# A change to a kernel

A Trainium2 kernel in raw Bass. Each change is traced through the code before it is run; then its result is given, and at the end why.

## The inputs

From the reference program:

~~~python
kernel_name = 'mk_adaln_d2_jaxref_r8_0a8568'
~~~

The reference program's inputs, by name, type and shape:

~~~text
L0_attn_x: float32 [8, 512, 128]
L0_attn_ddlerp_w: float32 [128, 128]
L0_attn_mix_r: float32 [128]
L0_attn_mix_k: float32 [128]
L0_attn_mix_v: float32 [128]
L0_attn_mix_g: float32 [128]
L0_attn_mix_w: float32 [128]
L0_attn_r_w: float32 [128, 128]
L0_attn_k_w: float32 [128, 128]
L0_attn_v_w: float32 [128, 128]
L0_attn_g_w: float32 [128, 128]
L0_attn_w_w: float32 [128, 128]
L0_attn_out_w: float32 [128, 128]
L0_attn_gn_weight: float32 [128]
L0_attn_gn_bias: float32 [128]
L0_ffn_ln_scale: float32 [128]
L0_ffn_ln_bias: float32 [128]
L0_ffn_gate_w: float32 [8, 128]
L0_ffn_Wg: float32 [8, 128, 256]
L0_ffn_Wu: float32 [8, 128, 256]
L0_ffn_Wd: float32 [8, 256, 128]
L0_ffn_sWg: float32 [128, 256]
L0_ffn_sWu: float32 [128, 256]
L0_ffn_sWd: float32 [256, 128]
L0_c: float32 [8, 128]
L0_wmod: float32 [128, 768]
L1_attn_pos_emb: float32 [1024, 128]
L1_attn_global_memory: float32 [1, 64, 128]
L1_attn_conv_w: float32 [128, 128, 4]
L1_attn_conv_b: float32 [128]
L1_attn_gate_w: float32 [256, 128]
L1_attn_gate_b: float32 [128]
L1_attn_out_w: float32 [128, 128]
L1_attn_out_b: float32 [128]
L1_ffn_Wgate: float32 [128, 8]
L1_ffn_bgate: float32 [8]
L1_ffn_W1: float32 [8, 128, 256]
L1_ffn_b1: float32 [8, 256]
L1_ffn_W2: float32 [8, 128, 256]
L1_ffn_b2: float32 [8, 256]
L1_ffn_Wg: float32 [8, 256, 256]
L1_ffn_bg: float32 [8, 256]
L1_ffn_Wl: float32 [8, 256, 256]
L1_ffn_bl: float32 [8, 256]
L1_ffn_W3: float32 [8, 256, 128]
L1_ffn_b3: float32 [8, 128]
L1_c: float32 [8, 128]
L1_wmod: float32 [128, 768]
~~~

## The kernel

This version passes the check below. Parts that the changes do not touch are left out, as marked.

~~~python
from contextlib import ExitStack
import concourse.bass as bass
from concourse import mybir
F32 = mybir.dt.float32
I32 = mybir.dt.int32
U32 = mybir.dt.uint32
ALU = mybir.AluOpType
ACT = mybir.ActivationFunctionType
AX = mybir.AxisListType.X
P = 128
NB, T = 8, 512
NT = T // P
H, DH = 16, 8
E, F = 8, 256
FC = F // P
WIN = 64
G = 64
HG = 4
NHG = H // HG
CAP = NB * T + P
MAXB = 2 * NB * T // P + E
YPAD = 2 * NB * T
ROW = P + 2
HB = 4
PASSES = MAXB // (2 * HB)
L1 = PASSES * 2 * HB
LN_EPS, GN_EPS, ROUTE_EPS = 1e-5, 0.00064, 1e-5
DECAY = 0.5 * 0.6065306597126334
RSQRT_MAGIC = 0x5F3759DF
(V_MIXR, V_MIXK, V_MIXV, V_MIXG, V_MIXW, V_GNW, V_GNB, V_LNS, V_LNB, V_CONVB, V_GATEB, V_B1) = range(12)
NV = V_B1
C_ID, C_CEN, C_AVG, C_ONE, C_TRI, C_HEAD, C_IOTA = 0, P, 2 * P, 3 * P, 4 * P, 5 * P, 5 * P + H
C_BASE = C_IOTA + E
C_DST = C_BASE + E
C_BLK = C_DST + 2 * NT
NC = C_BLK + MAXB
W_DD, W_R, W_K, W_V, W_G, W_W, W_O = range(7)
M_GA, M_SB, M_CB, M_GB = range(4)
def build(nc, io):
    nc.disable_value_cache = True
    with ExitStack() as ctx:
        def sb(name, shape, dt=F32):
            return ctx.enter_context(nc.sbuf_tensor(name, shape, dt))
        def sem(name):
            return ctx.enter_context(nc.semaphore(name))
        bank = [ctx.enter_context(nc.psum_tensor(f"bank{i}", [P, 512], F32)) for i in range(8)]
# ... lines 47 to 80 left out
        X = x[:, :, :]
# ... lines 82 to 94 left out
        lgT = [rows[:, 3:5, :], w0d_rows[:, 0:2, :]]
        oT = w0d_rows[:, 2, :]
        xhf = w0d_rows[:, 3, :].rearrange("p (t d) -> p t d", t=NT)
        h2T1 = rows[:, 8, :]
# ... lines 99 to 104 left out
        region = sb("region", [P, H, T])
# ... lines 106 to 126 left out
        bT = rows[:, 8:10, :].rearrange("p a (c n) -> p (a c) n", c=2)
        bO = rows[:, 10:12, :].rearrange("p a (c n) -> p (a c) n", c=2)
        bG = region[:, 0:2, :].rearrange("p a (c n) -> p (a c) n", c=2)
        bYs = tuple(r.rearrange("p h (k d) -> p h k d", k=HB) for r in (region[:, 2:4, :], hh[:, :, :]))
# ... lines 131 to 170 left out
        M_NAMES = "ld00 ld01 ld10 ld11 sc00 sc01 sc10 sc11 tin xT up s z tz zT dn s2 g o to oT out yb y".split()
# ... lines 172 to 174 left out
            def __missing__(self, name):
                assert name in names, name
                self[name] = sem(name)
                return self[name]
        S = Semaphores()
        R_STEPS = (19, 18)
        ROUTE_BANK = (6, 2)
        block = ctx.enter_context(nc.Block())
        def bc(ap, n, axis):
            ap = ap.unsqueeze(axis)
            shape = list(ap.shape)
            shape[axis] = n
            return ap.to_broadcast(shape)
# ... lines 188 to 204 left out
        SCAT = 2 * NT * 16
        TAB_STEPS, Q_STEPS, MOD_STEPS = 17, 12, 6
        SCALE = float(DH) ** -0.5
        NU = NT * 2 * NHG
# ... lines 209 to 212 left out
        def score_bank(u):
            return (0, 1, 7)[u % NU % 3]
        def steps(b, u):
            return b * total_steps + STEP_OF[u] if u >= 0 else (b - 1) * total_steps + STEP_OF[u + NU]
# ... lines 217 to 224 left out
        def passes(eng, l, body):
            with eng.Fori(0, PASSES // 2) as i:
                body(i * 2 + l * PASSES, i, 0, False)
                body(i * 2 + (l * PASSES + 1), i, 1, False)
            body((l + 1) * PASSES - 1, PASSES // 2, 0, True)
        def experts_of(engine, l, g):
            n = (g - l * PASSES) * 2 * HB
            ap = tab[0:1, 1, n:n + 2 * HB] if isinstance(n, int) else tab[0:1, 1, bass.ds(n, 2 * HB)]
            return nc.values_load_multi_w_load_instructions(ap, engines=[engine], min_val=0, max_val=E - 1,
                                                             skip_runtime_bounds_check_because="the table's second row is the expert's number cut at E - 1")[1]
        def uses(l, i, p):
            return i + l * ((PASSES + 1) // 2 - p)
        def blk(ap, l, g, h, k):
            n = (g - l * PASSES) * 2 * HB + h * HB + k
            return ap[:, n:n + 1] if isinstance(n, int) else ap[:, bass.ds(n, 1)]
        TICKS = 2 * DH
# ... lines 241 to 251 left out
        def settled(eng):
            eng.sem_inc(S["settled"], 1)
        def pad_rows(eng, engine, e0):
            rows_ = nc.values_load_multi_w_load_instructions(padrow[0:1, e0:e0 + E // 2], engines=[engine], min_val=0,
                                                             max_val=(E - 1) * CAP + NB * T)[1]
            for e in range(e0, e0 + E // 2):
                eng.dma_start(io["slots"][bass.ds(rows_[e - e0], P), :], io["padrows"][e * P:(e + 1) * P, :]).then_inc(S["pad"], 16)
# ... lines 259 to 268 left out
            def load_mods(l, b):
                sp.dma_start(mrow[:, :, :].rearrange("p k d -> p (k d)"),
                             io["mods"][l, bass.ds(b, 1), :].squeeze(0).partition_broadcast(P)).then_inc(S["load_m"], 16)
# ... lines 272 to 283 left out
                def load_next(g, i, p):
                    for h in range(2):
                        sp.wait_ge(S[f"m_sc{p}{h}"], uses(l, i, p) * 16 * HB)
                        settled(sp)
                        load_half(g, p, h)
# ... lines 289 to 297 left out
            def all_scattered(l):
                for p in range(2):
                    for h in range(2):
                        sp.wait_ge(S[f"m_sc{p}{h}"], uses(l + 1, 0, p) * 16 * HB)
            def one(ap, b):
                return ap[b:b + 1] if isinstance(b, int) else ap[bass.ds(b, 1)]
            def load_a(b):
                sp.dma_start(xa, one(xsrc, b).squeeze(0)).then_inc(S["load_a"], 16)
            def front(b, p):
                pass
# ... lines 308 to 334 left out
            def load_front(b):
                sp.dma_start(xf, one(xres, b).squeeze(0)).then_inc(S["load_f"], 16)
                sp.dma_start(yin, one(yres, b).squeeze(0)).then_inc(S["load_f"], 16)
                sp.dma_start(mgb, one(io["mods"][0, :, M_GB * P:(M_GB + 1) * P], b).squeeze(0).partition_broadcast(P)).then_inc(S["load_f"], 16)
            def store_front(b):
                sp.wait_ge(S["c_x0"], b * 3 + 3)
                settled(sp)
                sp.dma_start(one(xres, b).squeeze(0), xf).then_inc(S["st_xf"], 16)
                sp.wait_ge(S["st_xf"], b * 16 + 16)
                settled(sp)
            def front(b, p):
                load_front(b)
                store_front(b)
# ... lines 348 to 378 left out
        def _(v):
            V = nc.vector
# ... lines 381 to 391 left out
                def link(ins, wait=True):
                    n[0] += 1
                    ins.then_inc(s, 1)
                    if wait:
                        v.wait_ge(s, b * R_STEPS[layer] + n[0])
# ... lines 397 to 433 left out
                def link(ins):
                    n[0] += 1
                    ins.then_inc(s, 1)
                    v.wait_ge(s, (b + layer * NB) * Q_STEPS + n[0])
# ... lines 438 to 452 left out
            def start_counts():
                V.tensor_copy(base[:, 0, :], consts[:, C_BASE:C_BASE + E]).then_inc(S["prep_q"], 1)
                V.tensor_copy(dcur[:, :, :].rearrange("p k t -> p (k t)"), consts[:, C_DST:C_DST + 2 * NT]).then_inc(S["prep_q"], 1)
# ... lines 456 to 458 left out
                def link(ins):
                    n[0] += 1
                    ins.then_inc(s, 1)
                    v.wait_ge(s, layer * TAB_STEPS + n[0])
# ... lines 463 to 483 left out
            def experts(l):
                def m(x):
                    return S["m_" + x]
# ... lines 487 to 497 left out
                def second(h):
                    v.wait_ge(S["load_bias"], 32)
                    for k in range(HB + 1):
                        n = g * 2 * HB + h * HB + k
                        if k < HB:
                            v.wait_ge(m("dn"), n - L1 + 1)
                            V.tensor_tensor(bS[:, k, :], bank[k][:, :], bgl[:, bass.ds(ex_of[h][k], 1), :].squeeze(1), ALU.add).then_inc(m("s2"), 1)
                        if k:
                            v.wait_ge(m("g"), n)
                            V.tensor_tensor(bO[:, k - 1, :], bG[:, k - 1, :], bS[:, k - 1, F:2 * F], ALU.mult).then_inc(m("o"), 1)
                def last(h):
                    for k in range(HB):
                        n = g * 2 * HB + h * HB + k
                        v.wait_ge(m("out"), g * 2 * HB + (h + 1) * HB)
                        V.tensor_tensor(bYb[:, k, :], bank[7][:, k * P:(k + 1) * P], b3[:, bass.ds(ex_of[h][k], 1), :].squeeze(1), ALU.add).then_inc(m("yb"), 1)
# ... lines 513 to 533 left out
                passes(v, l, body)
            def add_experts(b, sem_, X, gate, yin=yin):
                y = yin[:, :, 0, :]
                V.tensor_tensor(y, y, yin[:, :, 1, :], ALU.add).then_inc(S[sem_], 1)
                v.wait_ge(S[sem_], 3 * b + 1)
                V.tensor_tensor(y, y, bc(gate, NT, 1), ALU.mult).then_inc(S[sem_], 1)
                v.wait_ge(S[sem_], 3 * b + 2)
                V.tensor_tensor(X, X, y, ALU.add).then_inc(S[sem_], 1)
                v.wait_ge(S[sem_], 3 * b + 3)
# ... lines 543 to 582 left out
            def stats_first(b):
                v.wait_ge(S["load_a"], 16 * b + 16)
                ln_stats(xa, "ln1_st", b, statsf, mvf)
            hs, h = hT[:, 0:T], hT[:, 1:T + 1]
            def shift(b):
                v.wait_ge(S["a_hT"], b + 1)
                V.tensor_tensor(dT, h, hs, ALU.subtract).then_inc(S["a_d"], 1)
# ... lines 590 to 599 left out
            def lerp_rv(b, p):
                v.wait_ge(S["a_B"], b + 1)
                V.scalar_tensor_tensor(out=xvs[p], in0=bT_, scalar=vecs[:, V_MIXV:V_MIXV + 1], in1=aT_,
                                       op0=ALU.mult, op1=ALU.add).then_inc(S["a_xv"], 1)
                V.scalar_tensor_tensor(out=xrs[p], in0=bT_, scalar=vecs[:, V_MIXR:V_MIXR + 1], in1=aT_,
                                       op0=ALU.mult, op1=ALU.add).then_inc(S["a_xr"], 1)
            def gate(b, p):
                v.wait_ge(S["a_tg"], b + 1)
                V.scalar_tensor_tensor(out=gss[p], in0=tg, scalar=1.0, in1=bank[2][:, :], op0=ALU.add,
                                       op1=ALU.mult).then_inc(S["a_gs"], 1)
            def keyed(b, p, j):
                v.wait_ge(S["a_vrep"], b * DH + j + 1)
                V.tensor_tensor(kv[:, j % 2, :], kSs[p], bank[3][:, :], ALU.mult).then_inc(S["a_kv"], 1)
            def scan(b, p, j, first):
                v.wait_ge(S["a_kv"], b * DH + j + 1)
                if j >= 2 or not first:
                    v.wait_ge(S["a_pr"], b * DH + j - 1)
                V.tensor_tensor_scan(out=st[:, j % 2, :], data0=decs[p], data1=kv[:, j % 2, :], initial=0.0,
                                     op0=ALU.mult, op1=ALU.add).then_inc(S["a_scan"], 1)
            def head_norm(b, part):
                n = [8 * part]
                def link(ins):
                    n[0] += 1
                    ins.then_inc(S["a_gn"], 1)
                    v.wait_ge(S["a_gn"], b * 16 + n[0])
# ... lines 625 to 640 left out
            def residual(b):
                v.wait_ge(S["load_b0"], 32 * b + 32)
                v.wait_ge(S["a_proj"], b + 1)
                V.tensor_tensor(Xf, Xf, bank[6][:, :], ALU.add).then_inc(S["a_x"], 1)
                v.wait_ge(S["a_x"], b + 1)
                ln_stats(X, "ln2_st", b)
# ... lines 647 to 654 left out
            def shared_product(b, c):
                v.wait_ge(S["b_su"], b * FC + c + 1)
                V.tensor_tensor(a_sb[:, c, :], s_sb[:, c, :], bank[(1, 5)[c]][:, :], ALU.mult).then_inc(S["b_a"], 1)
            def add_shared(b):
                v.wait_ge(S["load_d"], 32 * b + 32)
                v.wait_ge(S["b_y"], b + 1)
                V.tensor_tensor(acc, bank[6][:, :].rearrange("p (t d) -> p t d", t=NT), bc(mgd, NT, 1),
                                ALU.mult).then_inc(S["b_x"], 1)
                v.wait_ge(S["b_x"], 2 * b + 1)
                V.tensor_tensor(xd, xd, acc, ALU.add).then_inc(S["b_x"], 1)
            def front(b, p):
                stats_first(b)
                shift(b)
                lerp(b)
                lerp_rv(b, p)
                gate(b, p)
            def step(i, p, units, prev, nxt, prev2):
                a, b, c, q = i + 1, i - 1, i - 2, 1 - p
                for t in range(TICKS):
# ... lines 674 to 681 left out
                    if nxt:
# ... lines 683 to 690 left out
                        if t == 14:
                            gate(a, q)
                    if prev2:
                        if t == 1:
# ... lines 695 to 717 left out
            def add_front(b, p):
                v.wait_ge(S["load_f"], 48 * b + 48)
                add_experts(b, "c_x0", xf, mgb)
            def stats_front(b, p):
                ln_stats(xf, "ln1_st", b + NB, statsf, mvf)
            def positions(b, p):
                v.wait_ge(S["c_hT"], b + 1)
                V.tensor_tensor(xTs[p], xTs[p], posT[:, :], ALU.add).then_inc(S["c_xT"], 1)
            def global_keys(b, p, hg):
                hs = slice(hg * HG, (hg + 1) * HG)
                v.wait_ge(S["c_comp"], b + 1)
                V.tensor_tensor(gm[p][:, hs, :], bc(gtT[:, :], HG, 1), bc(headmask[:, hs], 2 * G, 2), ALU.mult).then_inc(S["c_gm"], 1)
# ... lines 730 to 759 left out
            def mix(b, p):
# ... lines 761 to 764 left out
                v.wait_ge(S["c_mix"], b + 1)
                V.scalar_tensor_tensor(out=oT, in0=eT, scalar=0.5, in1=lgT[p][:, 0, :], op0=ALU.mult,
                                       op1=ALU.add).then_inc(S["c_oT"], 1)
            def residual(b, p):
                v.wait_ge(S["load_k"], 32 * b + 32)
                v.wait_ge(S["c_proj"], b + 1)
                V.tensor_tensor(Xf, Xf, bank[2][:, :], ALU.add).then_inc(S["c_x"], 1)
                v.wait_ge(S["c_x"], b + 1)
                ln_stats(X, "ln2_st", b + NB)
            def modulate(b, p):
                v.wait_ge(S["c_xh2"], 4 * b + 4)
                v.wait_ge(S["pay_free"], NB + b + 1)
                V.tensor_tensor(h2, xh[:, :, :], bc(mrow[:, M_CB, :], NT, 1), ALU.mult).then_inc(S["c_h2"], 1)
                v.wait_ge(S["c_h2"], 2 * b + 1)
                V.tensor_tensor(h2, h2, bc(mrow[:, M_SB, :], NT, 1), ALU.add).then_inc(S["c_h2"], 1)
            def front(b, p):
                add_front(b, p)
                stats_front(b, p)
                positions(b, p)
                for hg in range(NHG):
                    global_keys(b, p, hg)
# ... lines 786 to 831 left out
        def _(p):
            G_ = nc.gpsimd
# ... lines 834 to 840 left out
            def normalise(s_xh, b, xh=xh, x=x, mv=mv, rstd=rstd):
                for t in range(NT):
                    if t == 0:
                        settled(p)
                    G_.tensor_scalar(xh[:, t, :], x[:, t, :], mv[:, t, 0:1], rstd[:, t:t + 1], ALU.subtract,
                                     ALU.mult).then_inc(S[s_xh], 1)
# ... lines 847 to 856 left out
            def scattered(l, b):
                p.wait_ge(S["scattered"], (b + l * NB) * SCAT + SCAT)
                p.sem_inc(S["pay_free"], 1)
# ... lines 860 to 870 left out
            def norm_first(b):
                ln_scale("ln1_st", "ln1_rs", b, vepsf, mvf, rstdf)
                normalise("a_xh1", b, xha, xa, mvf, rstdf)
            def decay(b, p_):
                p.wait_ge(S["a_tz"], b + 1)
                settled(p)
                G_.tensor_scalar(decs[p_], decs[p_], 1.0, DECAY, ALU.add, ALU.mult).then_inc(S["a_dec"], 1)
            def received(b, j, first):
                p.wait_ge(S["a_scan"], b * DH + j + 1)
                p.wait_ge(S["a_rS"], b * DH + j + 1)
                if j >= 2 or not first:
                    p.wait_ge(S["a_acc"], b * DH + j - 1)
                G_.tensor_tensor(pr[:, j % 2, :], st[:, j % 2, :], rS[:, j % 2, :], ALU.mult).then_inc(S["a_pr"], 1)
            def front(b, p_):
                norm_first(b)
                decay(b, p_)
# ... lines 887 to 914 left out
            def norm_front(b, q):
                ln_scale("ln1_st", "ln1_rs", b + NB, vepsf, mvf, rstdf)
                normalise("c_xh1", b, xhf, xf, mvf, rstdf)
            def local_keys(b, q, half):
                p.wait_ge(S["c_xT"], b + 1)
                settled(p)
                for h in range(H):
                    G_.tensor_scalar(xm[half][:, h, :], xTs[q][:, half * 2 * P:(half + 1) * 2 * P], headmask[:, h:h + 1], None,
                                     ALU.mult).then_inc(S["c_xm"], 1)
            def gated_out(b):
                p.wait_ge(S["load_k"], 32 * b + 32)
                G_.tensor_tensor(owg[:, :], wo1[:, :], mrow[:, M_GA, :], ALU.mult).then_inc(S["c_owg"], 1)
                G_.tensor_tensor(obg[:, :], outb[:, :], mrow[0:1, M_GA, :], ALU.mult).then_inc(S["c_owg"], 1)
            def difference(b, q):
                p.wait_ge(S["c_nev"], b * NT + NT)
                G_.tensor_tensor(dT, lgT[q][:, 1, :], lgT[q][:, 0, :], ALU.subtract).then_inc(S["c_dl"], 1)
            def front(b, q):
                norm_front(b, q)
                local_keys(b, q, 0)
# ... lines 934 to 939 left out
                        p.wait_ge(S["c_S"], i * NU)
                    local_keys(i, q, 1)
                if prev:
                    gated_out(b)
                    difference(b, q_)
                if nxt:
                    p.wait_ge(S["c_S"], i * NU + NU // 2)
                    local_keys(i + 1, q_, 0)
                if prev:
                    ln_scale("ln2_st", "ln2_rs", b + NB)
                    normalise("c_xh2", b)
                    scatter(1, b, 0)
                    scatter(1, b, 1)
                    scattered(1, b)
            attention_rows(p, front, step)
            results(1)
        @block.scalar
        def _(a):
            A = nc.scalar
            a.wait_ge(S["load_w"], 16 * len(loads))
            for l in range(2):
                A.activation(siluc[:, l, :], cT[:, l, :], ACT.Silu).then_inc(S["silu_c"], 1)
            a.wait_ge(S["small_ev"], 4)
            a.wait_ge(S["prep_v"], 30)
            def vec(i):
                return vecs[:, i:i + 1]
            def col(l, k, b):
                return modT[:, l, k, b:b + 1] if isinstance(b, int) else modT[:, l, k, bass.ds(b, 1)]
            def second_copy(l, b):
                a.wait_ge(S["a_h2" if l == 0 else "c_h2"], 2 * b + 2)
                A.activation(pay[:, 1, :, 0:P], h2, ACT.Copy).then_inc(S["copied"], 1)
            def modulate_first(b):
                a.wait_ge(S["a_tr"], b + 1)
                A.activation(hT[:, 1:T + 1], bank[0][:, :], ACT.Identity, scale=col(0, 1, b), bias=col(0, 0, b)).then_inc(S["a_hT"], 1)
            def decide(b):
                a.wait_ge(S["a_dd"], b + 1)
                A.activation(tT, bank[1][:, :], ACT.Tanh).then_inc(S["a_t1"], 1)
                a.wait_ge(S["a_t1"], b + 1)
                A.activation(tT, tT, ACT.Tanh, scale=0.5).then_inc(S["a_t2"], 1)
            def key(b, p):
                a.wait_ge(S["a_k"], b + 1)
                A.activation(kSs[p], bank[0][:, :], ACT.Copy).then_inc(S["a_kS"], 1)
            def decay(b, p):
                a.wait_ge(S["a_z"], b + 1)
                A.activation(decs[p], bank[1][:, :], ACT.Tanh, scale=0.5).then_inc(S["a_tz"], 1)
            def gate_tanh(b):
                a.wait_ge(S["a_g"], b + 1)
                A.activation(tg, bank[2][:, :], ACT.Tanh, scale=0.5).then_inc(S["a_tg"], 1)
            def reception(b, j, first):
                a.wait_ge(S["a_rrep"], b * DH + j + 1)
                if j >= 2 or not first:
                    a.wait_ge(S["a_pr"], b * DH + j - 1)
                A.activation(rS[:, j % 2, :], bank[4][:, :], ACT.Copy).then_inc(S["a_rS"], 1)
            def squares(b):
                a.wait_ge(S["a_acc"], (b + 1) * DH)
                A.activation(accS, bank[7][:, :], ACT.Copy).then_inc(S["a_sq"], 1)
                A.activation(sq, bank[7][:, :], ACT.Square).then_inc(S["a_sq"], 1)
            def front(b, p):
                modulate_first(b)
                decide(b)
                key(b, p)
                decay(b, p)
                gate_tanh(b)
            def step(i, p, units, prev, nxt, prev2):
                n, b, c, q = i + 1, i - 1, i - 2, 1 - p
                for t in range(TICKS):
                    if prev and t == 0:
                        squares(b)
                    if units and t % 2 == 0:
                        reception(i, t // 2, not prev)
                    if nxt:
                        if t == 5:
                            modulate_first(n)
                        if t == 7:
                            decide(n)
                        if t == 10:
                            key(n, q)
                        if t == 11:
                            decay(n, q)
                        if t == 13:
                            gate_tanh(n)
                    if prev2:
                        if t == 1:
                            a.wait_ge(S["r_sorted"], c + 1)
                            A.activation(ex[:, :, :], ex[:, :, :], ACT.Exp).then_inc(S["r_exp"], 1)
                            for k in range(FC):
                                a.wait_ge(S["b_uv"], c * FC + k + 1)
                                A.activation(s_sb[:, k, :], bank[(0, 2)[k]][:, :], ACT.Silu).then_inc(S["b_su"], 1)
                    if prev:
                        if t == 7:
                            a.wait_ge(S["a_onT"], b + 1)
                            A.activation(y1, bank[5][:, :], ACT.Identity, scale=gnv[:, 0:1], bias=gnv[:, 1:2]).then_inc(S["a_y1"], 1)
                        if t == 14:
                            second_copy(0, b)
                            a.wait_ge(S["a_h2p"], b + 1)
                            A.activation(h2T, bank[5][:, :], ACT.Copy).then_inc(S["a_h2T"], 1)
            recurrent_rows(a, front, step)
            def experts(l):
                def m(x):
                    return S["m_" + x]
                def num(h, k):
                    return g * 2 * HB + h * HB + k
                def inputs_T(h):
                    a.wait_ge(m("tin"), 2 * g + h + 1)
                    A.activation(bxT[:, h % 2, :], bank[4][:, :], ACT.Copy).then_inc(m("xT"), 1)
                def turned(h, k, s_in, s_out):
                    a.wait_ge(m(s_in), num(h, k) + 1 - (L1 if s_in == "to" else 0))
                    A.activation(bT[:, k, :], bank[5 + k % 2][:, 0:2 * P], ACT.Copy).then_inc(m(s_out), 1)
                def gate(h, k):
                    if l == 0:
                        a.wait_ge(m("up"), num(h, k) + 1)
                        A.activation(bG[:, k, :], bank[k][:, 0:F], ACT.Silu).then_inc(m("g"), 1)
                    else:
                        a.wait_ge(m("s2"), num(h, k) - L1 + 1)
                        A.activation(bG[:, k, :], bS[:, k, 0:F], ACT.Silu).then_inc(m("g"), 1)
                def weigh(h, k):
                    if l == 0:
                        a.wait_ge(m("out"), num(h, HB - 1) + 1)
                    else:
                        a.wait_ge(m("yb"), num(h, k) - L1 + 2)
                    src = bank[7][:, k * P:(k + 1) * P] if l == 0 else bYb[:, k, :]
                    A.activation(bY[:, h, k, :], src, ACT.Copy, scale=xin[:, h, k, P:P + 1]).then_inc(m("y"), 1)
                if l == 0:
                    a.sem_inc(m("y"), 1)
                def gates(*hk):
                    for h, k in hk:
                        gate(h, k)
                def weighs(h):
                    for k in range(HB):
                        weigh(h, k)
                def z_T(*hk):
                    for h, k in hk:
                        turned(h, k, "tz", "zT")
                def body(g_, i_, p, last):
                    nonlocal g, xin, bY
                    g, xin, bY = g_, xins[p], bYs[p]
                    if l == 0:
                        gates((0, 0), (0, 1), (0, 2), (0, 3))
                        inputs_T(1)
                        z_T((0, 0), (0, 1), (0, 2))
                        gate(1, 0)
                        z_T((0, 3))
                        gates((1, 1), (1, 2))
                        weighs(0)
                        gate(1, 3)
                        if not last:
                            inputs_T(2)
                        z_T((1, 0), (1, 1), (1, 2), (1, 3))
                        weighs(1)
                    else:
                        def end(h):
                            for k in range(HB):
                                turned(h, k, "to", "oT")
                        inputs_T(1)
                        z_T((0, 0), (0, 1))
                        gate(0, 0)
                        z_T((0, 2))
                        gate(0, 1)
                        z_T((0, 3))
                        gates((0, 2), (0, 3))
                        end(0)
                        z_T((1, 0), (1, 1))
                        gate(1, 0)
                        z_T((1, 2))
                        weigh(0, 0)
                        gate(1, 1)
                        z_T((1, 3))
                        weigh(0, 1)
                        gate(1, 2)
                        weigh(0, 2)
                        gate(1, 3)
                        weigh(0, 3)
                        if not last:
                            inputs_T(2)
                        end(1)
                        weighs(1)
                a.wait_ge(S["m_tab"], (l + 1) * TAB_STEPS)
                pad_rows(a, mybir.EngineType.Activation, E // 2)
                g, xin, bY = l * PASSES, None, None
                inputs_T(0)
                passes(a, l, body)
            experts(0)
            def modulate_front(b, p):
                a.wait_ge(S["c_tr"], b + 1)
                A.activation(xTs[p], bank[2][:, :], ACT.Identity, scale=col(1, 1, b), bias=col(1, 0, b)).then_inc(S["c_hT"], 1)
            def compressed(b):
                a.wait_ge(S["c_conv"], b + 1)
                A.activation(gtT[:, 0:G], bank[2][:, 0:G], ACT.Identity, bias=vec(V_CONVB)).then_inc(S["c_comp"], 1)
            def local_values(b, p):
                a.wait_ge(S["c_va_t"], b + 1)
                A.activation(vaug[p][:, :, :, 0:DH].rearrange("p t h c -> p (t h) c"),
                             bank[2][:, :].rearrange("p (a c) -> p a c", c=DH), ACT.Copy).then_inc(S["c_va"], 1)
            def global_values(b, p):
                a.wait_ge(S["c_gaug_t"], b + 1)
                A.activation(gaug[p][:, :, 0:DH], bank[2][:, 0:P].rearrange("p (h c) -> p h c", c=DH), ACT.Copy).then_inc(S["c_gaug"], 1)
            def exps(b, u):
                src = (u // NHG) % 2
                parts = [(0, P, 0, P)] if src == 0 else [(0, WIN, 0, WIN), (WIN, P, WIN, P)]
                a.wait_ge(S["c_sub"], steps(b, u))
                for (p0, p1, k0, k1) in parts:
                    e_ = eS[src][p0:p1, u % 2, :, k0:k1]
                    A.activation(e_, e_, ACT.Exp, scale=SCALE).then_inc(S["c_exp"], 1)
            def evac(b, u, first):
                a.wait_ge(S["c_tr2"], b * NU + u + 1)
                if u >= 2 or not first:
                    a.wait_ge(S["c_pv"], b * NU + u - 1)
                A.activation(eT2[:, u % 2, :, :], bank[3 + u % 2][:, :].rearrange("p (h k) -> p h k", h=HG),
                             ACT.Copy).then_inc(S["c_ev"], 1)
            def mixed_T(b, p, t):
                a.wait_ge(S["c_ntr"], b * NT + t + 1)
                A.activation(lgT[p][:, :, t * P:(t + 1) * P], bank[5 + t % 2][:, 0:2 * P].rearrange("p (s k) -> p s k", s=2),
                             ACT.Copy).then_inc(S["c_nev"], 1)
            def gate_tanh(b):
                a.wait_ge(S["c_gate"], b + 1)
                A.activation(tT, bank[2][:, :], ACT.Tanh, scale=0.5, bias=gnv[:, 2:3]).then_inc(S["c_tm"], 1)
            def front(b, p):
                modulate_front(b, p)
                compressed(b)
                local_values(b, p)
                global_values(b, p)
            def step(i, p, units, prev, nxt):
                b, q = i - 1, 1 - p
                for u in range(NU):
                    if units:
                        exps(i, u)
                        if u >= 2:
                            evac(i, u - 2, not prev)
                    if u < 2 and prev:
                        evac(b, NU + u - 2, False)
                    if u % (2 * NHG) == 6 and units and u > 6:
                        mixed_T(i, p, u // (2 * NHG) - 1)
                    if u == 6 and prev:
                        mixed_T(b, q, NT - 1)
                    if nxt:
                        if u == 8:
                            modulate_front(i + 1, q)
                        if u == 13:
                            compressed(i + 1)
                        if u == 15:
                            local_values(i + 1, q)
                        if u == 17:
                            global_values(i + 1, q)
                    if prev:
                        if u == 18:
                            gate_tanh(b)
                        if u == 27:
                            second_copy(1, b)
                        if u == 28:
                            a.wait_ge(S["c_h2p"], b + 1)
                            A.activation(h2T1, bank[2][:, :], ACT.Copy).then_inc(S["c_h2T"], 1)
                        if u == 30:
                            a.wait_ge(S["r_sorted"], b + NB + 1)
                            A.activation(ex[:, :, :], ex[:, :, :], ACT.Exp).then_inc(S["r_exp"], 1)
            attention_rows(a, front, step)
            experts(1)
        @block.tensor
        def _(t_):
            M = nc.tensor.matmul
            def tile(i):
                return slice(i * P, (i + 1) * P)
            def transposes(out_bank, src):
                for t in range(NT):
                    ins = nc.tensor.transpose(out_bank[:, tile(t)], src[:, t, :], ident)
                return ins
            def project(out, src, layer):
                for t in range(NT):
                    ins = M(out[:, tile(t)], src[:, tile(t)], owg[:, :], start=True, stop=layer == 0)
                    if layer == 1:
                        ins = M(out[:, tile(t)], ones1[:, :], obg[:, :], start=False, stop=True)
                return ins
            def logits(layer, h2T=h2T):
                for t in range(NT):
                    ins = M(bank[ROUTE_BANK[layer]][:, t * E:(t + 1) * E], h2T[:, tile(t)], gatec[:, layer, :], start=True, stop=True)
                return ins
            def rank(l, b):
                t_.wait_ge(S["q_m"], b + l * NB + 1)
                ms = msum[:, :, :].rearrange("p t e -> p (t e)")
                M(bank[ROUTE_BANK[l]][:, 64:64 + NT * E], consts[:, C_TRI:C_TRI + P], ms, start=True, stop=True)
                M(bank[ROUTE_BANK[l]][:, 128:128 + NT * E], consts[:, C_ONE:C_ONE + P], ms, start=True, stop=True).then_inc(S["q_p"], 1)
            t_.wait_ge(S["load_w"], 16 * len(loads))
            t_.wait_ge(S["prep_v"], 30)
            t_.wait_ge(S["silu_c"], 2)
            M(bank[7][:, 0:E], avg, gatetmp[:, :], start=True, stop=True)
            M(bank[7][:, E:2 * E], lnb_bc, gate0[:, :], start=True, stop=True)
            for l in range(2):
                for k, chunk in enumerate((0, 1, 3, 4)):
                    o = 64 + (l * 4 + k) * NB
                    ins = M(bank[7][:, o:o + NB], wmod[:, l, tile(chunk)], siluc[:, l, :], start=True, stop=True)
            ins.then_inc(S["small_mm"], 1)
            for l in range(2):
                M(bank[l][0:NB, 0:3 * P], siluc[:, l, :], wmod[:, l, 2 * P:5 * P], start=True, stop=True)
                M(bank[l][0:NB, 3 * P:4 * P], siluc[:, l, :], wmod[:, l, 5 * P:6 * P], start=True, stop=True).then_inc(S["mod_mm"], 1)
            t_.wait_ge(S["mod_done"], MOD_STEPS)
            t_.wait_ge(S["small_ev"], 4)
            def first_T(b):
                t_.wait_ge(S["a_xh1"], 4 * b + 4)
                transposes(bank[0], xha).then_inc(S["a_tr"], 1)
            def decide(b):
                t_.wait_ge(S["a_hT"], b + 1)
                M(bank[1][:, :], wa0[:, W_DD, :], hT[:, 0:T], start=True, stop=True).then_inc(S["a_dd"], 1)
            def mixed(b, out, w, i, s):
                t_.wait_ge(S["a_B"], b + 1)
                M(out[:, :], wa0[:, w, :], aT_, start=True, stop=False)
                M(out[:, :], wmix[:, i, :], bT_, start=False, stop=True).then_inc(S[s], 1)
            def key(b):
                mixed(b, bank[0], W_K, 0, "a_k")
            def decay(b):
                mixed(b, bank[1], W_W, 2, "a_z")
            def gate(b):
                mixed(b, bank[2], W_G, 1, "a_g")
            def repeated(b, p, j, first):
                if j == 0:
                    t_.wait_ge(S["a_xr"], b + 1)
                if j or not first:
                    t_.wait_ge(S["a_kv"], b * DH + j)
                M(bank[3][:, :], wrep[:, 1, j, :], xvs[p], start=True, stop=True).then_inc(S["a_vrep"], 1)
                if j or not first:
                    t_.wait_ge(S["a_rS"], b * DH + j)
                M(bank[4][:, :], wrep[:, 0, j, :], xrs[p], start=True, stop=True).then_inc(S["a_rrep"], 1)
            def accumulate(b, j, first):
                if j == 0 and not first:
                    t_.wait_ge(S["a_sq"], 2 * b)
                t_.wait_ge(S["a_pr"], b * DH + j + 1)
                for t in range(NT):
                    ins = M(bank[7][:, tile(t)], pr[:, j % 2, tile(t)], center, start=(j == 0 and t == 0),
                            stop=(j == DH - 1 and t == NT - 1), skip_group_check=True)
                ins.then_inc(S["a_acc"], 1)
            def front(b, p):
                first_T(b)
                decide(b)
                key(b)
                decay(b)
                gate(b)
            def up(b, c):
                M(bank[(0, 2)[c]][:, :], wsh[:, tile(c)], h2T, start=True, stop=True)
                M(bank[(1, 5)[c]][:, :], wsh[:, F + c * P:F + (c + 1) * P], h2T, start=True, stop=True).then_inc(S["b_uv"], 1)
            def step(i, p, units, prev, nxt, prev2):
                a, b, c, q = i + 1, i - 1, i - 2, 1 - p
                for t in range(TICKS):
                    if units:
                        if t % 2 == 0:
                            repeated(i, p, t // 2, not prev)
                            if t:
                                accumulate(i, t // 2 - 1, not prev)
                        if t == TICKS - 1:
                            accumulate(i, DH - 1, not prev)
                    if prev2:
                        if t == 0:
                            t_.wait_ge(S["a_h2T"], c + 1)
                            logits(0).then_inc(S["a_lg"], 1)
                            if nxt or units or prev:
                                t_.wait_ge(S["a_gs"], c + 2)
                            up(c, 0)
                        if t == 1:
                            up(c, 1)
                        if t == 2:
                            rank(0, c)
                        if t == 4:
                            t_.wait_ge(S["q_f"], (c + 1) * Q_STEPS)
                            t_.wait_ge(S["b_a"], c * FC + FC)
                            for k in range(NT):
                                for f in range(FC):
                                    ins = M(bank[6][:, tile(k)], a_sb[:, f, tile(k)], wshd[:, f, :], start=f == 0, stop=f == FC - 1)
                            ins.then_inc(S["b_y"], 1)
                    if nxt:
                        if t == 5:
                            first_T(a)
                        if t == 6:
                            decide(a)
                        if t == 10:
                            key(a)
                        if t == 11:
                            decay(a)
                        if t == 12:
                            gate(a)
                    if prev:
                        if t == 7:
                            t_.wait_ge(S["a_on"], b + 1)
                            transposes(bank[5], on).then_inc(S["a_onT"], 1)
                        if t == 9:
                            t_.wait_ge(S["a_owg"], b + 1)
                            t_.wait_ge(S["a_y"], b + 1)
                            if prev2:
                                t_.wait_ge(S["b_x"], 2 * c + 1)
                            project(bank[6], y1, 0).then_inc(S["a_proj"], 1)
                        if t == 14:
                            t_.wait_ge(S["a_h2"], 2 * b + 2)
                            transposes(bank[5], h2).then_inc(S["a_h2p"], 1)
            recurrent_rows(t_, front, step)
            def experts(l):
                def m(x):
                    return S["m_" + x]
                def num(h, k):
                    return g * 2 * HB + h * HB + k
                def inputs_T(h):
                    q = par ^ (h // 2)
                    x_ = xins[q]
                    t_.wait_ge(m(f"ld{q}{h % 2}"), (uses(l, i + (h // 2) * par, q) + 1) * 16 * HB)
                    for k in range(HB):
                        ins = nc.tensor.transpose(bank[4][:, tile(k)], x_[:, h % 2, k, 0:P], ident)
                    ins.then_inc(m("tin"), 1)
                def up(h, k):
                    if k == 0:
                        if h == 0:
                            ex = experts_of(mybir.EngineType.PE, l, g)
                            ex_of[0], ex_of[1] = ex[:HB], ex[HB:]
                        t_.wait_ge(m("xT"), 2 * g + h + 1)
                    w = (w0uv if l == 0 else w12)[:, bass.ds(ex_of[h][k], 1), :].squeeze(1)
                    if h and l == 0:
                        t_.wait_ge(m("z"), num(h, k) - HB + 1)
                    if h and l == 1:
                        t_.wait_ge(m("s2"), num(h, k) - L1 - HB + 1)
                    M(bank[k][:, :], bxT[:, h, tile(k)], w, start=True, stop=True).then_inc(m("up"), 1)
                def turn(h, k, src, s_in, s_out, s_free):
                    n = num(h, k) - (L1 if s_in == "o" else 0)
                    t_.wait_ge(m(s_in), n + 1)
                    if k >= 2:
                        t_.wait_ge(m(s_free), n - 1)
                    for c in range(FC):
                        ins = nc.tensor.transpose(bank[5 + k % 2][:, tile(c)], src[:, k, tile(c)], ident)
                    ins.then_inc(m(s_out), 1)
                def second(h, k):
                    t_.wait_ge(m("zT"), num(h, k) + 1)
                    for c in range(FC):
                        ins = M(bank[k][:, :], bT[:, k, tile(c)], wgl[:, bass.ds(ex_of[h][k], 1), c, :].squeeze(1), start=c == 0, stop=c == FC - 1)
                    ins.then_inc(m("dn"), 1)
                def out(h, k):
                    t_.wait_ge(m("zT" if l == 0 else "oT"), num(h, k) - l * L1 + 1)
                    if k == 0:
                        t_.wait_ge(m("y" if l == 0 else "yb"), num(h, 0) - l * L1 + 1)
                    w = w0d if l == 0 else w1d
                    for c in range(FC):
                        ins = M(bank[7][:, tile(k)], bT[:, k, tile(c)], w[:, bass.ds(ex_of[h][k], 1), c, :].squeeze(1), start=c == 0, stop=c == FC - 1)
                    ins.then_inc(m("out"), 1)
                t_.wait_ge(S["m_tab"], (l + 1) * TAB_STEPS)
                t_.wait_ge(S["load_w2"], 16 * len(loads_later))
                def ups(h):
                    for k in range(HB):
                        up(h, k)
                def z_turn(*hk):
                    for h, k in hk:
                        turn(h, k, bZ, "z", "tz", "zT")
                def body(g_, i_, p, last):
                    nonlocal g, i, par
                    g, i, par = g_, i_, p
                    if l == 0:
                        ups(0)
                        inputs_T(1)
                        z_turn((0, 0), (0, 1))
                        out(0, 0)
                        z_turn((0, 2))
                        up(1, 0)
                        out(0, 1)
                        z_turn((0, 3))
                        up(1, 1)
                        out(0, 2)
                        up(1, 2)
                        out(0, 3)
                        up(1, 3)
                        if not last:
                            inputs_T(2)
                        z_turn((1, 0), (1, 1))
                        out(1, 0)
                        z_turn((1, 2))
                        out(1, 1)
                        z_turn((1, 3))
                        out(1, 2)
                        out(1, 3)
                    else:
                        def middle(h):
                            z_turn((h, 0), (h, 1))
                            second(h, 0)
                            z_turn((h, 2))
                            second(h, 1)
                            z_turn((h, 3))
                            second(h, 2)
                            second(h, 3)
                        def end(h):
                            turn(h, 0, bO, "o", "to", "oT")
                            turn(h, 1, bO, "o", "to", "oT")
                            out(h, 0)
                            turn(h, 2, bO, "o", "to", "oT")
                            out(h, 1)
                            turn(h, 3, bO, "o", "to", "oT")
                            out(h, 2)
                            out(h, 3)
                        ups(0)
                        inputs_T(1)
                        middle(0)
                        ups(1)
                        end(0)
                        middle(1)
                        if not last:
                            inputs_T(2)
                        end(1)
                g, i, par, ex_of = l * PASSES, 0, 0, [None, None]
                inputs_T(0)
                passes(t_, l, body)
            experts(0)
            def front_T(b):
                t_.wait_ge(S["c_xh1"], 4 * b + 4)
                transposes(bank[2], xhf).then_inc(S["c_tr"], 1)
            def compress(b, p):
                t_.wait_ge(S["c_xT"], b + 1)
                for k in range(4):
                    ins = M(bank[2][:, 0:G], convw[:, k, :], xTs[p][:, k:4 * G:4], start=k == 0, stop=k == 3)
                ins.then_inc(S["c_conv"], 1)
            def local_values(b, p):
                t_.wait_ge(S["c_comp"], b + 1)
                for t in range(NT):
                    ins = nc.tensor.transpose(bank[2][:, tile(t)], xTs[p][:, tile(t)], ident)
                ins.then_inc(S["c_va_t"], 1)
            def global_values(b):
                t_.wait_ge(S["c_va"], b + 1)
                nc.tensor.transpose(bank[2][:, 0:P], gtT[:, :], ident).then_inc(S["c_gaug_t"], 1)
            def scores(b, p, u, first):
                t, src, hg = u // (2 * NHG), (u // NHG) % 2, u % NHG
                last = max(w for w in range(-NU, u) if score_bank(w) == score_bank(u))
                if last >= 0 or not first:
                    t_.wait_ge(S["c_sub"], steps(b, last))
                q = xTs[p][:, tile(t)]
                if src == 0:
                    if t == 0:
                        t_.wait_ge(S["c_gm"], b * NHG + hg + 1)
                    keys = gm[p][:, hg * HG:(hg + 1) * HG, :]
                else:
                    if t % 2 == 0:
                        t_.wait_ge(S["c_xm"], (b * 2 + t // 2) * H + (hg + 1) * HG)
                    keys = xm[t // 2][:, hg * HG:(hg + 1) * HG, tile(t % 2)]
                M(bank[score_bank(u)][:, :], q, keys, start=True, stop=True).then_inc(S["c_S"], 1)
            def turn(b, u, first):
                src = (u // NHG) % 2
                t_.wait_ge(S["c_exp"], steps(b, u))
                if u >= 2 or not first:
                    t_.wait_ge(S["c_ev"], b * NU + u - 1)
                for h in range(HG):
                    ins = nc.tensor.transpose(bank[3 + u % 2][:, tile(h)], eS[src][:, u % 2, h, :], ident)
                ins.then_inc(S["c_tr2"], 1)
            def values(b, p, u):
                t, src, hg = u // (2 * NHG), (u // NHG) % 2, u % NHG
                t_.wait_ge(S["c_ev"], b * NU + u + 1)
                for h in range(HG):
                    head = hg * HG + h
                    o = (src * H + head) * (DH + 1)
                    val = gaug[p][:, head, :] if src == 0 else vaug[p][:, t, head, :]
                    ins = M(bank[5 + t % 2][:, o:o + DH + 1], eT2[:, u % 2, h, :], val, start=True, stop=True)
                ins.then_inc(S["c_pv"], 1)
            def turn_out(b, t, first):
                t_.wait_ge(S["c_nrm"], b * 2 * NT + 2 * t + 2)
                if t or not first:
                    t_.wait_ge(S["c_nev"], b * NT + t)
                for s in range(2):
                    ins = nc.tensor.transpose(bank[5 + t % 2][:, tile(s)], pvn[:, s, :, :].rearrange("p h c -> p (h c)"), ident)
                ins.then_inc(S["c_ntr"], 1)
            def front(b, p):
                front_T(b)
                compress(b, p)
                local_values(b, p)
                global_values(b)
            def step(i, p, units, prev, nxt):
                b, q = i - 1, 1 - p
                for u in range(NU):
                    if units:
                        if u == 2:
                            t_.wait_ge(S["c_va"], i + 1)
                            t_.wait_ge(S["c_gaug"], i + 1)
                        scores(i, p, u, not prev)
                        if u >= 3:
                            turn(i, u - 3, not prev)
                        if u >= 4:
                            values(i, p, u - 4)
                    if prev:
                        if u < 3:
                            turn(b, NU + u - 3, False)
                        if u < 4:
                            values(b, q, NU + u - 4)
                    if u % (2 * NHG) == 6 and units and u > 6:
                        turn_out(i, u // (2 * NHG) - 1, not prev)
                    if u == 6 and prev:
                        turn_out(b, NT - 1, False)
                    if nxt:
                        if u == 8:
                            front_T(i + 1)
                        if u == 13:
                            compress(i + 1, q)
                        if u == 15:
                            local_values(i + 1, q)
                        if u == 17:
                            global_values(i + 1)
                    if prev:
                        if u == 19:
                            if nxt:
                                t_.wait_ge(S["c_gaug"], i + 2)
                            t_.wait_ge(S["c_nev"], b * NT + NT)
                            M(bank[2][:, :], gwT[:, 0, :], lgT[q][:, 1, :], start=True, stop=False)
                            M(bank[2][:, :], gwT[:, 1, :], lgT[q][:, 0, :], start=False, stop=True).then_inc(S["c_gate"], 1)
                        if u == 23:
                            t_.wait_ge(S["c_owg"], 2 * b + 2)
                            t_.wait_ge(S["c_oT"], b + 1)
                            project(bank[2], oT, 1).then_inc(S["c_proj"], 1)
                        if u == 28:
                            t_.wait_ge(S["c_h2"], 2 * b + 2)
                            transposes(bank[2], h2).then_inc(S["c_h2p"], 1)
                        if u == 30:
                            t_.wait_ge(S["c_h2T"], b + 1)
                            logits(1, h2T1).then_inc(S["c_lg"], 1)
                        if u == 31:
                            rank(1, b)
            attention_rows(t_, front, step)
            experts(1)
def kernel(**inputs):
    import numpy as np
    import concourse.bacc as bacc
    from concourse.bass_utils import run_bass_kernel_spmd
    v = {k: np.asarray(a) for k, a in inputs.items()}
    C = np.ascontiguousarray
    ins = {}
    ins["x"] = C(v["L0_attn_x"])
    eye = np.eye(P, dtype=np.float32)
    group = np.kron(np.eye(H, dtype=np.float32), np.ones((DH, DH), np.float32))
    ins["consts"] = C(np.concatenate([eye, eye - group / DH, np.full((P, P), 1.0 / P, np.float32),
                                      np.ones((P, P), np.float32), np.triu(np.ones((P, P), np.float32), 1),
                                      np.kron(np.eye(H, dtype=np.float32), np.ones((DH, 1), np.float32)),
                                      np.tile(np.arange(E, dtype=np.float32), (P, 1)),
                                      np.tile(np.arange(E, dtype=np.float32) * CAP, (P, 1)),
                                      (2 * (np.arange(NT)[None, None] * P + np.arange(P)[:, None, None])
                                       + np.arange(2)[None, :, None]).reshape(P, 2 * NT),
                                      np.tile(np.arange(MAXB, dtype=np.float32), (P, 1))], axis=1).astype(np.float32))
    cols = [v["L0_attn_mix_" + c] for c in "rkvgw"]
    cols = [cols[0], cols[1], cols[2], cols[3], cols[4], v["L0_attn_gn_weight"], v["L0_attn_gn_bias"],
# ... lines 1570 to 1597 left out
    io = {n: nc.dram_tensor("in_" + n, a.shape, F32, kind="ExternalInput").ap() for n, a in ins.items()}
    io["out"] = nc.dram_tensor("out_x", (NB, T, P), F32, kind="ExternalOutput").ap()
    io["xres"] = nc.dram_tensor("xres", (NB, T, P), F32, kind="Internal").ap()
    io["mods"] = nc.dram_tensor("mods", (2, NB, 4 * P), F32, kind="Internal").ap()
    io["slots"] = nc.dram_tensor("slots", (E * CAP + E * P, ROW), F32, kind="Internal").ap()
    io["y"] = nc.dram_tensor("y", (YPAD + 2 * E * P, P), F32, kind="Internal").ap()
# ... lines 1604 to 1607 left out
~~~

## The check

Each version is built for the chip and then run in the instruction-level simulator with its race detector on. The run must end, and the outputs must be finite and agree with the reference within bounds. A version can fail by a data race, a semaphore race, a deadlock, NaN or inf, wrong values, a read of memory that it has not written, or a refusal by the build. The simulator fills memory that was never written with NaN and refuses most reads of bytes that still belong to an earlier tile. The race detector takes semaphore waits and drains, with what follows from them, as order. Queue order serves between TensorE's matmuls and transposes, except in the row-tile case below; on another engine it does not order a compute instruction's write after an earlier compute instruction's read, whatever the distance. It also counts as data races, when nothing orders them, two engines on one PSUM bank and 32-partition quadrant, reads included; two matmuls from different row tiles of one tiling mode into one bank and quadrant; and two Pool instructions in which different Q7 cores both read or both write the same 16 partitions, the cores being counted from each operand's start partition. A wait on an engine's compute instruction covers its earlier compute instructions. Most reads of SBUF or PSUM bytes last written under another tensor's name are refused, padding included.

## Change 1, to the kernel above

~~~diff
--- before.py
+++ after.py
@@ -1087,8 +1087,8 @@
                         z_T((1, 0), (1, 1), (1, 2), (1, 3))
                         weighs(1)
                     else:
-                        def end(h):
-                            for k in range(HB):
+                        def o_T(*hk):
+                            for h, k in hk:
                                 turned(h, k, "to", "oT")
                         inputs_T(1)
                         z_T((0, 0), (0, 1))
@@ -1096,8 +1096,11 @@
                         z_T((0, 2))
                         gate(0, 1)
                         z_T((0, 3))
-                        gates((0, 2), (0, 3))
-                        end(0)
+                        o_T((0, 0))
+                        gate(0, 2)
+                        o_T((0, 1))
+                        gate(0, 3)
+                        o_T((0, 2), (0, 3))
                         z_T((1, 0), (1, 1))
                         gate(1, 0)
                         z_T((1, 2))
@@ -1105,13 +1108,15 @@
                         gate(1, 1)
                         z_T((1, 3))
                         weigh(0, 1)
+                        o_T((1, 0))
                         gate(1, 2)
                         weigh(0, 2)
+                        o_T((1, 1))
+                        weigh(0, 3)
                         gate(1, 3)
-                        weigh(0, 3)
                         if not last:
                             inputs_T(2)
-                        end(1)
+                        o_T((1, 2), (1, 3))
                         weighs(1)
                 a.wait_ge(S["m_tab"], (l + 1) * TAB_STEPS)
                 pad_rows(a, mybir.EngineType.Activation, E // 2)
@@ -1413,10 +1418,10 @@
                             second(h, 1)
                             z_turn((h, 3))
                             second(h, 2)
+                            turn(h, 0, bO, "o", "to", "oT")
                             second(h, 3)
+                            turn(h, 1, bO, "o", "to", "oT")
                         def end(h):
-                            turn(h, 0, bO, "o", "to", "oT")
-                            turn(h, 1, bO, "o", "to", "oT")
                             out(h, 0)
                             turn(h, 2, bO, "o", "to", "oT")
                             out(h, 1)
~~~

### Trace

1. The diff, hunk by hunk.
 - ACT `end(h)` becomes `o_T(*hk)`, with the same `turned(h, k, "to", "oT")`: reads `bank[5 + k % 2]`, writes `bT[:, k, :]`, increments `m_oT`.
 - ACT, half 0, layer 1: `gates((0, 2), (0, 3)); end(0)` becomes oT00, gate02, oT01, gate03, oT02, oT03. This touches `bG`, `bS`, `bT`, `m_to`, `m_s2`, `m_g`.
 - ACT, half 1: oT10 moves before gate12, oT11 after `weigh(0, 2)`, `weigh(0, 3)` ahead of gate13; oT12 and oT13 stay behind `inputs_T(2)`.
 - PE: the "o" turns of k = 0 and 1 leave `end(h)` and enter `middle(h)`, one before and one after `second(h, 3)`. Banks 5 and 6, `bO`, `m_o`, `m_to`.

2. The new orders for one layer-1 pass.
 - PE: up00..03, `inputs_T(1)`, z00, z01, dn00, z02, dn01, z03, dn02, o00, dn03, o01, up10..13, out00, o02, out01, o03, out02, out03. Then the same middle with h = 1, `inputs_T(2)`, out10, o12, out11, o13, out12, out13.
 - ACT: xT1, zT00, zT01, g00, zT02, g01, zT03, oT00, g02, oT01, g03, oT02, oT03, zT10, zT11, g10, zT12, y00, g11, zT13, y01, oT10, g12, y02, oT11, y03, g13, xT2, oT12, oT13, y10..13.
 - DVE `second(h)`: s2 0, s2 1, o0, s2 2, o1, s2 3, o2, o3.
 The DVE `body` and its z step are left out.

3. Could o00 overwrite bank 5 while ACT still copies z02 from it? For k = 0, `turn` skips `if k >= 2: t_.wait_ge(m(s_free), n - 1)`, so the guard must come from elsewhere. Just before it, PE ran `second(h, 2)`, which opens with `t_.wait_ge(m("zT"), num(h, k) + 1)`. At g with relative number 0 that is three zT copies of this pass, so zT02 has finished with bank 5. Closed by that wait.

4. The same question for o01 on bank 6, last holding z03. It stands after `second(h, 3)`, whose zT wait is for (0, 3), four copies. Placed one instruction earlier, the wait would have covered only zT02; as printed, zT03 is covered. In half 1 the waits are num(1, 2) + 1 and num(1, 3) + 1, with the same result.

5. Later users of banks 5 and 6.
 - o02 waits oT for n - 1, with n = num(0, 2) - L1. In the first layer-1 pass num(0, 2) - L1 is 2, so oT >= 1, meaning oT00 done.
 - o03 waits oT >= 2, meaning oT01.
 - z10 has no free wait, but out02 and out03 before it wait oT >= 3 and 4, so both banks are drained.
 - z00 of the next pass follows out12 and out13, which wait oT >= 7 and 8.
 No PE write overlaps an ACT read.

6. Does oT00 destroy `bT[:, 0, :]` before dn00 has read it? `turned` waits `m("to")` for o00, which is a PE instruction after dn00, dn01 and dn02. The PSUM page of the Trainium skill says matmuls start and complete in program order, and a wait on an engine's compute instruction covers its earlier compute instructions. For slots 2 and 3, o02 and o03 lie later still. In the other direction, zT10 overwrites slot 0, which out00 reads; zT10 waits on z10, issued after out00..03. Closed.

7. Semaphore counts. `m_to` rises in PE order o00, o01, o02, o03, o10, o11, o12, o13. ACT consumes and raises `m_oT` in that same order. In the first pass oT00 waits for 1, oT01 for 2, oT10 for 5, oT13 for 8. In the second pass num grows by 8 and all targets shift by 8. `m_g` stays (0, 0)..(1, 3), and `m_y` still gives y03 before y10. Each has one producing engine in its layer, so no wait is met by another increment.

8. Deadlock, half 0. PE at o00 waits `m_o` 1: DVE needs dn00, dn01 and g00. g00 precedes zT02 on ACT, and dn02 already needed zT02, so g00 has issued. ACT at oT00 needs o00, and PE needs nothing after zT02 to get there. PE at dn03 needs zT03, which ACT issued before oT00. PE at o01 waits o1 on DVE: s2 02 (from dn02) and g01, the latter before zT03. ACT's g02 waits s2 02, which sits before o1 on DVE. oT01 then needs o01, and g03 needs s2 03 from dn03. DVE's o2 and o3 follow g02 and g03. No back edge.

9. Does o01 now standing before `ups(1)` close a cycle? up1k waits `m("s2")` of (0, k), produced by `second(0)`. Since `up` of half 1 already needs those s2, `second(0)` cannot depend on the z products of half 1. DVE can therefore reach o1 without up10. Closed.

10. Deadlock, half 1. y00 waits `m("yb")`, from `last(0)`, which needs all four outs of half 0. The order of `last(0)` against `second(1)` is in the left-out DVE `body`. It can be inferred: y00 precedes g11 on ACT in both versions, and `second(1)` cannot finish without g11, so `last(0)` must precede `second(1)` in a version that ends. Then oT10 needs o10: dn12 (zT12 issued), DVE o0 of half 1 (dn10, dn11, g10 issued). g12 needs dn12. oT11 needs o11: dn13 (zT13 issued), o1 (s2 12, g11 issued). g13 needs dn13. xT2 needs PE's `inputs_T(2)`, right after o11; its load wait is on the other parity's `xins`. oT12 needs DVE o2, behind g12 and s2 13. out10 also waits yb of half 0. All go forward.

11. DVE buffers whose reuse leaned on the moved instructions.
 - `bO[:, 0]` is rewritten by o0 of half 1 after a dn11 wait; PE read it at o00, earlier than dn11.
 - Among the printed DVE writes, `bS[:, k]` is rewritten by s2 1k. ACT's gate read is covered because DVE waited `m("g")` for each k in half 0; DVE's own multiply read is covered because dn1k follows o00..o03 on PE, and each of those waited `m_o`.
 - `bG[:, k]`: g1k waits s2 1k, which follows DVE o 0k.
 Each keeps its order.

12. `bYb[:, 3]` is the risk of moving y03. `last(1)` overwrites it after `v.wait_ge(m("out"), g * 2 * HB + (h + 1) * HB)`. out13 waits oT13, and ACT issues oT13 after y03, so the wait covers y03's read. y02 and y01 are earlier still. Had oT13 been moved ahead of y03, this would have opened; it was not.

13. Names and the last trip. No `end(` call remains on ACT; `gates` is still used in layer 0. PE `end` keeps four outs and two turns. With `last` true, `inputs_T(2)` is skipped on both engines. Operands and engines are unchanged: fp32 transposes into PSUM, ACT copies to SBUF.

14. Weighing: no fault was found. The riskiest new access is o01 writing bank 6 without a free wait, closed by `t_.wait_ge(m("zT"), num(h, k) + 1)` in `second(h, 3)` just before it. The remaining doubt is the unprinted DVE `body`. The forecast is a pass.

Verdict before the run: it passes the check (chance of passing: 93 in 100).

### Result

The version passed the check.

## Why change 1 passed

A near version failed with a data race:

~~~text
RaceCondition: Single-core race (core 0)
WRITE(region) without proper synchronization with prior op READ(region) which is Activation instruction #1187, but this WRITE is only synchronized with Activation instructions through #1186.
Prior Instruction I-16972 : ACT Activation wait:S[m_yb]>=R[Activation_tmp_16969] out=[dt.float32@region_set+1408:[[8192, 128], [1, 128]]] in=[dt.float32@region_set+2432:[[8192, 128], [1, 128]], 0, dt.float32@xin_set+518:[[1040, 128], [1, 1]], 0] func=ActivationFunctionType.Copy  update:S[m_y]++1
[cut]
~~~

From that version to this one:

~~~diff
--- before.py
+++ after.py
@@ -1113,9 +1113,9 @@
                         weigh(0, 2)
                         o_T((1, 1))
+                        weigh(0, 3)
                         gate(1, 3)
                         if not last:
                             inputs_T(2)
                         o_T((1, 2), (1, 3))
-                        weigh(0, 3)
                         weighs(1)
                 a.wait_ge(S["m_tab"], (l + 1) * TAB_STEPS)
~~~

The easiest place to break is slot 3 of `bYb`. ACT reads it in `weigh(0, 3)`, and DVE's `last(1)` writes it again. DVE's guard in `last(1)` itself is `v.wait_ge(m("out"), g * 2 * HB + (h + 1) * HB)`. That wait reaches ACT through PE: `out(1, 3)` waits `m("oT")` for the copy `turned(1, 3, "to", "oT")`. The check counts a wait on an engine's compute instruction as covering its earlier compute instructions, so every ACT compute read issued before that copy is covered. Here `weigh(0, 3)` stands before `gate(1, 3)`, hence before `o_T((1, 2), (1, 3))`.

The near version put `weigh(0, 3)` directly after that `o_T`. Its message fits: the prior read is #1187, and the write is synchronized only through #1186, one instruction short. The read's input offset 2432 lies 1024 past its output 1408, which is 1024 + 3 * 128, `bY` at h = 0, k = 3. The scale offset 518 is 3 * 130 + 128, the same h and k. The writer is cut from the message; it is likely `last(1)` at k = 3.

The early "o" turns on banks 5 and 6 hold as well: each follows a `second(h, k)` whose `m("zT")` wait covers ACT's last copy from that bank.

On a chip. No chip run of this version is shown, and a pass in the simulator leaves that open.

The trace in hindsight. The forecast was right. Step 12 decided it: out13 waits oT13, which ACT issues after y03. It also foresaw the near failure, "Had oT13 been moved ahead of y03, this would have opened". Step 14 put bank 6 first as the riskiest access; that one is closed by the wait it quotes. 

Step 10 rested on the left-out DVE `body`, inferring from y00 before g11 that `last(0)` precedes `second(1)`. The run ended, which settles the doubt about a deadlock there for the check.

To carry over. When reads on one engine are reordered around the copy whose semaphore indirectly frees their buffer, follow the overwriting engine's wait back to that copy and check that every read of the buffer is still issued before it.
